# A change to a kernel

A Trainium2 kernel in raw Bass. Each change is traced through the code before it is run; then its result is given, and at the end why.

## The inputs

From the reference program:

~~~python
kernel_name = 'mk_gps_d1_gnn_r8_f9cb1d'
~~~

The reference program's inputs, by name, type and shape:

~~~text
x: float32 [1250, 1024]
src: int32 [40000]
dst: int32 [40000]
L0_gnn_W: float32 [1024, 1024]
L0_gnn_b: float32 [1024]
L0_mix_Wq: float32 [1024, 1024]
L0_mix_bq: float32 [1024]
L0_mix_Wk: float32 [1024, 1024]
L0_mix_bk: float32 [1024]
L0_mix_Wv: float32 [1024, 1024]
L0_mix_bv: float32 [1024]
L0_mix_Wo: float32 [1024, 1024]
L0_mix_bo: float32 [1024]
L0_ffn_clip_x: float32 [1]
L0_ffn_clip_down: float32 [1]
L0_ffn_w_gate: float32 [352, 1024]
L0_ffn_w_up: float32 [352, 1024]
L0_ffn_w_down: float32 [1024, 352]
~~~

## The kernel

This version passes the check below. Parts that the changes do not touch are left out, as marked.

~~~python
from contextlib import ExitStack
import concourse.bass as bass
from concourse import mybir
ALU = mybir.AluOpType
ACT = mybir.ActivationFunctionType
AX = mybir.AxisListType
F32 = mybir.dt.float32
F16 = mybir.dt.float16
BF16 = mybir.dt.bfloat16
I32 = mybir.dt.int32
U32 = mybir.dt.uint32
U16 = mybir.dt.uint16
I8 = mybir.dt.int8
P = 128
HALF = 512
N, D = 1250, 1024
T = -(-N // P)
LAST = N - (T - 1) * P
NP = T * P
K = D // P
# ... lines 21 to 23 left out
EC = 125
# ... lines 25 to 28 left out
G = 3
KV_GROUPS, LATE_GROUPS, Q_GROUPS = 4, 5, (16, 12)
GROUPS = T * KV_GROUPS + (T - 2) * LATE_GROUPS + sum(Q_GROUPS)
CP = GROUPS * G
FF = 352
FB = -(-FF // P)
FR = [min(P, FF - P * b) for b in range(FB)]
# ... lines 36 to 40 left out
NCH = [(0, 256), (256, 512), (768, 256), (1024, N - 1024)]
# ... lines 42 to 47 left out
def gps_layer(nc, x, src, dst, gnn_W, gnn_b, Wq, bq, Wk, bk, Wv, bv, Wo, bo,
              clip_x, clip_down, w_gate, w_up, w_down, out):
    with ExitStack() as ctx:
        def sb(name, shape, dt):
            return ctx.enter_context(nc.sbuf_tensor(name, shape, dt))
        def sems(*names):
            return {n: ctx.enter_context(nc.semaphore(n)) for n in names}
        bank = [ctx.enter_context(nc.psum_tensor(f"bank{i}", [P, HALF], F32)) for i in range(8)]
        proj, kv_acc, tp, agg = bank[0:2], bank[2:4], bank[4:6], bank[6:8]
        m_bank = tp + proj
        SLOT = K * HALF
        EXTRA = 8 * SLOT + 11 * D
        mem = sb("mem", [P, EXTRA + 2 * P + 1024 + 2 * D // 4 + FB * NP // 4], F32)
        def part(at, *dims, dt=F32):
            size = 1
            for d in dims:
                size *= d
            words = size * {F16: 2, BF16: 2, I8: 1}.get(dt, 4) // 4
            a = mem[:, at:at + words]
            if dt != F32:
                a = a.bitcast(dt)
            if len(dims) == 2:
                a = a.rearrange("p (a b) -> p a b", b=dims[1])
            if len(dims) == 3:
                a = a.rearrange("p (a b c) -> p a b c", b=dims[1], c=dims[2])
            return a
# ... lines 74 to 77 left out
        RAW = XIN + 2 * D
        w_raw = [part(0 if i == 1 else RAW, K, HALF) for i in range(8)]
        QT = RAW + SLOT
        qT = part(QT, T, 2 * K, P, dt=F16)
        k_t, v_t = [[part(QT + (2 * j + i) * HALF, HALF) for i in range(2)] for j in range(2)]
        bk_b, bv_b = [part(QT + 2 * D + i * D, D) for i in range(2)]
        e_src, e_dst = [part(QT + 4 * D + 3 * EC * i, 3, EC) for i in range(2)]
        e_tmp = part(QT + 4 * D + 6 * EC, 3, EC)
        bq_rows = part(QT + 6 * D, P)[0:K]
        XT = QT + T * D
# ... lines 88 to 100 left out
        at = 2 * D
# ... lines 102 to 104 left out
        at += FB * D // 2
        d_row = part(at, D)
        at += D
        ones_m = part(at, P)
        diag = part(at + P, 4, P)
        assert at + 5 * P <= 2 * SLOT
        C0 = XT
        H0 = 2 * SLOT
# ... lines 113 to 120 stand in the diff
        assert FB * NP * 3 // 2 + 4 * D <= T * D
        max_diag = part(EXTRA, 2, P)
        at = EXTRA + 2 * P
        q8 = [part(at + i * D // 4, D, dt=I8) for i in range(4)]
        at += D
        raw8 = [part(at + i * D // 4, D, dt=I8) for i in range(2)]
        at += 2 * D // 4
        h8 = part(at, FB, NP, dt=I8)
        counts = sb("counts", [P, NP * T], U16)
        keyT = sb("keyT", [P, CP + 2 * G], F32)
        loT = sb("loT", [P, CP + 2 * G], F32)
        base_row = sb("base_row", [1, CP], I32)
        iota_w = sb("iota_w", [P, G, WC], BF16)
        iota_p = sb("iota_p", [P, P], BF16)
        hot_dst_mem = sb("hot_dst", [P, D], BF16)
# ... lines 136 to 142 stand in the diff
        cols = sb("cols", [P, 256], F32)
        col_at = [0]
        def col(n=1):
# ... lines 146 to 151 left out
        mx, m_col, ones, s_d, rs_d, max_inv = col(T), col(), col(), col(), col(), col()
# ... lines 153 to 155 left out
        bq_c = sb("bq_c", [P, K], F32)
        clip = sb("clip", [P, 8], F32)
        flags = sb("flags", [1, 2], I32)
        ones_r = sb("ones_r", [1, P], F32)
# ... lines 160 to 166 stand in the diff
                  "m_hi", "m_lo", "max_col", "max_T")
        SB = sems("xb_in0", "xb_in1", "x_bias", "a_ready", "mix_full", "agg_full", "mix_moved", "agg_moved",
                  "b_var", "b_rstd", "b_max", "a_more", "a_more_used")
        SF = sems("raw_in0", "raw_in1", "wq_ready", "w16_ready", "wT_full", "wT_moved", "diag", "drow_full")
        SC = sems("clip_in", "c_step", "m_prev", "m_ready", "m_all", "exp", "silu_table", "h_max", "h_rs", "h_8", "hq_first", "d_row", "gus", "xn_columns", "affine", "q_ready", "qT_full",
# ... lines 172 to 189 left out
        def kv_halves(h, t, groups):
            half = 0 if isinstance(t, int) and (h, t) == (0, 2) else len(groups) // 2
            return groups[:half], groups[half:]
        def kv_groups(h, t, par):
            n, first = KV_GROUPS, (T * h + t - 2) * KV_GROUPS
            if h == 1 and not isinstance(t, int):
                n, first = LATE_GROUPS, T * KV_GROUPS + (t - 2) * LATE_GROUPS
            return [(first + i, (n * par + i) % 2) for i in range(n)]
        def q_groups(c, q, j):
            n = Q_GROUPS[c] // 8
            extra = Q_GROUPS[c] % 8 // 4
            first = T * KV_GROUPS + (T - 2) * LATE_GROUPS + sum(Q_GROUPS[:c]) + q * (Q_GROUPS[c] // 2)
            at = j * n + j // 2 * extra
            return [(first + at + i, (at + i) % 2) for i in range(n + extra * (j % 2))]
# ... lines 204 to 206 left out
        moves_of = [1 if kind == "gu" else 2 for kind, _, _ in pieces]
        UNIT = [(c, b) for c in range(len(NCH)) for b in range(FB)]
        HQ_PARTS = [(0, P), (P, P), (2 * P, 2 * P), (4 * P, 3 * P), (7 * P, 3 * P)]
        WEIGHTS_AFTER = {(1, K - 1): ((6, 0), (6, 1)), (2, 1): ((7, 0),), (2, 2): ((7, 1),)}
# ... lines 211 to 219 stand in the diff
        block = ctx.enter_context(nc.Block())
        @block.sync
        def _(sp):
# ... lines 223 to 251 stand in the diff
            load_w(2)
            load_x(3)
            for t in range(4, T):
                load_x(t, LAST if t == T - 1 else P)
            load_w(3)
            load_w(4)
            for i in (5, 6, 7):
                load_w(i)
            def load_wo(n):
                sp.dma_start(wo[n], Wo.rearrange("(k p) n -> p k n", p=P)[:, :, n * HALF:(n + 1) * HALF]).then_inc(SM[f"wo_in{n}"], 16)
            sp.wait_ge(SM["deg_full"], 1)
            sp.wait_ge(SM["max_col"], 1)
            load_wo(0)
            sp.wait_ge(S["g_full"], T)
            load_wo(1)
            sp.wait_ge(SM["prod_full"], PAIRS)
            sp.dma_start(gb_b, gnn_b.rearrange("(a n) -> a n", a=1).broadcast_to([P, D])).then_inc(SM["gb_in"], 16)
            sp.dma_start(x_t[0], x[0:P, :]).then_inc(SB["xb_in0"], 16)
            sp.dma_start(x_t[1], x[P:2 * P, :]).then_inc(SB["xb_in1"], 16)
            sp.wait_ge(SM["prod_full"], 2 * PAIRS)
            sp.dma_start(bo_b, bo.rearrange("(a n) -> a n", a=1).broadcast_to([P, D])).then_inc(SM["bo_in"], 16)
            def load_piece(i):
                kind, a, b = pieces[i]
                if i < 2:
                    sp.wait_ge(SM["prod_full"], 2 * PAIRS)
                else:
                    sp.wait_ge(SF["wq_ready"], i - 1)
                if kind == "gu":
                    sp.dma_start(raw[i % 2][0:FR[b], :], (w_gate, w_up)[a][b * P:b * P + FR[b], :]).then_inc(SF[f"raw_in{i % 2}"], 16)
# ... lines 281 to 285 left out
            for t in range(T - 2):
                for i in {6: (8, 9), 7: ()}.get(t, (t + 2,)):
                    load_piece(i)
                sp.wait_ge(SB["b_max"], t + 1)
                rows = LAST if t == T - 3 else P
                sp.dma_start(x_t[t % 2][0:rows, :], x[P * (t + 2):P * (t + 2) + rows, :]).then_inc(SB[f"xb_in{t % 2}"], 16)
            def store_out(t, rows):
                for n in range(2):
                    sp.wait_ge(SC[f"y_ready{n}"], t + 1)
                sp.dma_start(out[bass.ds(P * t, rows), :],
                             x2[0:rows, bass.ds(t, 1), :].rearrange("p a d -> p (a d)")).then_inc(SC["stored"], 16)
            with sp.Fori(0, T - 1) as t:
                store_out(t, P)
            store_out(T - 1, LAST)
            sp.wait_ge(SC["stored"], 16 * T)
# ... lines 301 to 307 stand in the diff
            pool.iota(iota_w[:, :, :], [[0, G], [1, WC]], base=0, channel_multiplier=0,
                      allow_small_or_imprecise_dtypes=True).then_inc(S["consts"], 1)
            pool.iota(iota_p[:, :], [[1, P]], base=0, channel_multiplier=0,
                      allow_small_or_imprecise_dtypes=True).then_inc(S["consts"], 1)
# ... lines 312 to 323 stand in the diff
                pool.wait_ge(S["adj_mm"], g + 1)
                pool.wait_ge(S["consts"], 3)
                one_hot_src(g + 2, i)
            pool.wait_ge(S["columns"], 2)
            pool.wait_ge(S["consts"], 3)
            one_hot_src(0, 0)
            one_hot_src(1, 1)
# ... lines 331 to 353 left out
            for t in range(T):
                s = slice(Y_DVE[t], D)
                pool.wait_ge(SC["y_moved"], 2 * t + 2)
                pool.wait_ge(S["consts"], 3)
                pool.tensor_tensor(x2[:, t, s], x2[:, t, s], y_t[t % 4][:, s], ALU.add).then_inc(SC["y_ready1"], 1)
        @block.tensor
        def _(pe):
            def transposes(t, par):
                pe.wait_ge(S["ln_done"], t + 1)
                for j in range(2):
                    if not (isinstance(t, int) and t == 0):
                        pe.wait_ge(S["xT_lo"], 2 * t + j - 1)
                        pe.wait_ge(S["xT_hi"], 2 * t + j - 1)
                    for k in range(4):
                        last = pe.transpose(tp[j][:, k * P:(k + 1) * P],
# ... lines 369 to 375 stand in the diff
                for c in range(G):
# ... lines 377 to 383 stand in the diff
                for at, (k, a, b) in enumerate(parts):
                    if fresh_x and (a, k) in ((0, 0), (0, 4), (1, 0), (1, 4)) and b == 0:
                        pe.wait_ge(S[("xT_hi", "xT_lo")[a]], 2 * t + k // 4 + 1)
                    if fresh_w and k in (0, 4) and a == 0:
                        pe.wait_ge(S[("w_hi", "w_lo")[b]], 2 * i + k // 4 + 1)
                    last = pe.matmul(o[:, :], xT[:, a * K + k, bass.ds(t * P, P)], w16[i][:, k, b, :],
# ... lines 390 to 395 stand in the diff
                s = T * h + t
                fixed = isinstance(t, int)
                rows = LAST if fixed and t == T - 1 else P
                pe.wait_ge(S["k_relu"], s + 1)
                pe.wait_ge(S["kv_evac"], 4 if fixed and s < 2 else 2 * s + 2)
                for p in range(4):
                    last = pe.matmul(kv_acc[h][:, p * P:(p + 1) * P], v_t[par][0:rows, p * P:(p + 1) * P],
                                     k_t[par][0:rows, p * P:(p + 1) * P], start=(fixed and t == 0 and p == 0),
                                     stop=(fixed and t == T - 1), skip_group_check=True)
# ... lines 405 to 412 stand in the diff
            transposes(2, 0)
            pe.wait_ge(S["kv_evac"], 2)
            node_unit(1, 1, proj[1], S["kv_full"])
# ... lines 416 to 418 left out
            for b, (c0, n) in enumerate(EB):
                pe.transpose(agg[0][0:EC, c0:c0 + n], e_dst[0:n, b, :], ident[0:n, 0:n])
# ... lines 421 to 423 left out
            pe.wait_ge(S["bias_in"], 48)
            pe.transpose(tp[0][:, C:C + K], bq_rows, ident[0:K, 0:K]).then_inc(S["edges_T"], 1)
            def tile(h, t, par, t2):
                s = T * h + t
                fixed = isinstance(t, int)
                beside_k, beside_v = kv_halves(h, t, kv_groups(h, t, par))
                pe.wait_ge(S["kv_evac"], 2 * s - 1)
# ... lines 431 to 437 left out
                if h == 0 and not (fixed and t == T - 1):
                    if fixed and t == 2:
                        pe.wait_ge(S["columns"], 5)
                    transposes(t + 1, 1 - par)
                pe.wait_ge(S["kv_evac"], 2 * s)
                node_unit(2 * h + 1, t, proj[1], S["kv_full"], beside_v, fresh_w=(h == 1 and fixed and t == 0))
            kv_tiles(pe, tile)
            def q_blocks(c, q):
                t0, n = QCH[c]
                for j in range(4):
                    if isinstance(q, int) and (c, q, j) == (0, 0, 1):
                        pe.wait_ge(S["kv_evac"], 4 * T)
                    pe.wait_ge(S["q_lo"], K * c + 4 * q + j + 1)
                    groups = q_groups(c, q, j) if c < 2 else []
                    for k in range(K):
                        for a, b in ((0, 0), (1, 0), (0, 1)):
                            w_q = w16_q[:, bass.ds(2 * K * q + 2 * k + b, 1), j * P:(j + 1) * P]
                            last = pe.matmul(proj[j % 2][:, 0:n * P], w_q.rearrange("p a n -> p (a n)"),
                                             xT[:, a * K + k, t0 * P:(t0 + n) * P],
                                             start=(k == 0 and a == b), stop=(k == K - 1 and b == 1))
                        if k == K - 1:
                            last.then_inc(S["q_full"], 1)
# ... lines 460 to 464 left out
            pe.wait_ge(S["kv_evac"], 4 * T - 1)
            pe.wait_ge(S["w_lo"], 12)
# ... lines 467 to 480 left out
            def g_tile(h, t, par):
                if not (isinstance(t, int) and h == 0):
                    pe.wait_ge(S["h_lo"], T * h + t - 1)
                node_unit(6 + h, t, proj[par], S["g_full"])
            pe.wait_ge(S["w_lo"], 14)
            pe.wait_ge(S["q_lo"], 3 * K + 1)
            g_tile(0, 0, 0)
            pe.wait_ge(SM["sources"], 1)
            for n in range(T):
                last = pe.matmul(agg[0][:, n:n + 1], sources[:, n * P:(n + 1) * P], ones, start=True, stop=True,
                                 skip_group_check=True)
            last.then_inc(SM["deg_full"], 1)
            pe.wait_ge(SM["max_col"], 1)
            pe.transpose(agg[1][0:1, 0:P], m_col, ident[:, :]).then_inc(SM["max_T"], 1)
            pe.wait_ge(S["q_lo"], 3 * K + 2)
            g_tile(0, 1, 1)
            pe.wait_ge(S["w_lo"], 16)
# ... lines 498 to 502 left out
            for n in range(2):
                pe.wait_ge(SM[f"wo_in{n}"], 16)
                for p in range(PAIRS):
# ... lines 506 to 508 left out
                    elif i == 2:
                        pe.wait_ge(S["h_lo"], 2 * T)
                    pe.matmul(m_bank[i % 4][:, :], kvs[:, p, :], wo[n][:, p, :], start=True,
                              stop=True).then_inc(SM["prod_full"], 1)
            def piece(i):
# ... lines 514 to 519 stand in the diff
                    n = FR[b]
                    for k in range(K):
                        last = pe.transpose(o[:, k * P:k * P + n], raw16[i % 2][0:n, k * P:(k + 1) * P], ident16[0:n, 0:n])
                else:
                    for j in range(FB):
                        n = FR[j]
                        for k in range(2):
                            last = pe.transpose(o[0:n, (2 * j + k) * P:(2 * j + k + 1) * P],
                                                raw16[i % 2][:, k * FF + j * P:k * FF + j * P + n], ident16[:, :])
                last.then_inc(SF["wT_full"], 1)
# ... lines 530 to 536 left out
            def tile_b(t, par, t2):
# ... lines 538 to 540 left out
                def aggregate(n, fresh):
                    for s, b in agg_matmuls:
                        last = pe.matmul(agg[n][:, :], a_t[par][:, s, :], h16[:, s, b * D + n * HALF:b * D + (n + 1) * HALF],
# ... lines 544 to 558 left out
                for n in range(2):
# ... lines 560 to 563 left out
                    for k in range(K):
                        for a, b in ((0, 0), (0, 1), (1, 0)):
                            q_k = qT[:, bass.ds(t, 1), a * K + k, :].rearrange("p a n -> p (a n)")
                            last = pe.matmul(proj[n][:, :], q_k, m16[b][:, k, n * HALF:(n + 1) * HALF],
                                             start=(k == 0 and a == b), stop=(k == K - 1 and a == 1))
                    last.then_inc(SB["mix_full"], 1)
# ... lines 570 to 578 left out
            pe.matmul(bank[2][:, P:P + LAST], ones_m[0:LAST, :], max_diag[0:LAST, 1, 0:LAST], start=True,
                      stop=True).then_inc(SC["m_all"], 1)
            def xq_tile(t):
                o = tp[t % 2][:, :].bitcast(BF16)
                pe.wait_ge(SC["q_ready"], t + 1)
# ... lines 584 to 590 stand in the diff
                (c0, w), n = NCH[c], FR[b]
                pair = (bank[0:2], bank[6:8])[u % 2]
                pe.wait_ge(SC["qT_moved"], -(-(c0 + w) // P))
                if u >= 2:
                    pe.wait_ge(SC["silu"], u - 1)
                    pe.wait_ge(SC["up_moved"], u - 1)
                for m in range(2):
                    for k in range(K):
                        last = pe.matmul(pair[m][0:n, 0:w], wguT[:, 2 * k + m, b * P:b * P + n],
                                         xqT[:, k, c0:c0 + w], start=(k == 0), stop=(k == K - 1))
                    last.then_inc(SC["gate_full"], 1)
# ... lines 602 to 606 left out
            for t in range(T):
# ... lines 608 to 611 left out
                for n in range(2):
                    if t >= 4:
                        pe.wait_ge(SC["y_moved"], 2 * t + n - 7)
                    for b in range(FB):
                        r = FR[b]
                        last = pe.matmul(y_bank[2 * (t % 4) + n][:, :], hq[0:r, b, t * P:(t + 1) * P],
                                         wdT[0:r, b, n * HALF:(n + 1) * HALF], start=(b == 0), stop=(b == FB - 1))
                    last.then_inc(SC["y_full"], 1)
        @block.scalar
        def _(act):
            def xT_high(t):
                for j in range(2):
                    act.wait_ge(S["xT_full"], 2 * t + j + 1)
                    act.wait_ge(S["consts"], 1)
                    act.activation(xT[:, 4 * j:4 * j + 4, bass.ds(t * P, P)], tp[j][:, :].rearrange("p (k n) -> p k n", n=P),
                                   ACT.Copy, scale=X_UP).then_inc(S["xT_hi"], 1)
            def weight_high(i, c):
                act.wait_ge(S[f"w_in{i}_{c}"], 16)
                if i == 2:
                    act.wait_ge(S["w_lo"], 4)
                elif i >= 4:
                    act.wait_ge(S["kv_full"], 4 * T if i >= 6 else 2 * T)
                act.activation(w16[i][:, 4 * c:4 * c + 4, 0, :], w_raw[i][:, 4 * c:4 * c + 4, :], ACT.Copy,
                               scale=W_UP).then_inc(S["w_hi"], 1)
            def relu_k(s, par):
                act.wait_ge(S["kv_evac"], s + 1 if isinstance(s, int) and s < 2 else 2 * s + 1)
                act.activation(k_t[par], k_t[par], ACT.Relu).then_inc(S["k_relu"], 1)
            weight_high(0, 0)
# ... lines 640 to 664 stand in the diff
                    act.activation(qT[:, t0:t0 + n, m, :], o.rearrange("p (t n) -> p t n", n=P),
                                   ACT.Copy).then_inc(S["q_hi"], 1)
                    for i in WEIGHTS_AFTER.get((c, m), ()):
                        weight_high(*i)
            act.wait_ge(SC["clip_in"], 32)
            act.activation(clip[:, 2:4], clip[:, 0:2], ACT.Exp, scale=-1.0).then_inc(SC["exp"], 1)
            for h in range(2):
                with act.Fori(0, T // 2) as t2:
                    for par in range(2):
                        t = 2 * t2 + par
                        act.wait_ge(S["g_full"], T * h + t + 1)
                        act.wait_ge(SM["dinv"], 3)
                        act.activation(h16[:, bass.ds(t, 1), h * HALF:(h + 1) * HALF].rearrange("p a n -> p (a n)"),
                                       proj[par][:, :], ACT.Copy, scale=dinv_up[:, bass.ds(t, 1)]).then_inc(S["h_hi"], 1)
            for i in range(2 * PAIRS):
                n, p = i // PAIRS, i % PAIRS
                act.wait_ge(SM["prod_full"], i + 1)
                act.activation(m16[0][:, p, n * HALF:(n + 1) * HALF], m_bank[i % 4][:, :], ACT.Copy).then_inc(SM["m_hi"], 1)
            act.wait_ge(SC["c_step"], 1)
            def piece16(i):
                rows, columns = (FR[pieces[i][2]], D) if pieces[i][0] == "gu" else (P, 2 * FF)
# ... lines 686 to 707 left out
            for j in range(2):
                act.activation(d_row[:, j * HALF:(j + 1) * HALF], kv_acc[j][:, :], ACT.Copy).then_inc(SC["d_row"], 1)
            act.activation(clip[:, 7:8], clip[:, 6:7], ACT.Silu).then_inc(SC["silu_table"], 1)
            def affine(t):
                if t >= 4:
                    act.wait_ge(SC["q_ready"], t - 3)
                act.activation(q8[t % 4], x2[:, t, :], ACT.Identity, bias=xn_shift[:, t:t + 1],
                               scale=xn_scale[:, t:t + 1]).then_inc(SC["affine"], 1)
            def xq_tile(t):
                act.wait_ge(SC["qT_full"], t + 1)
# ... lines 718 to 725 stand in the diff
                act.wait_ge(SC["gate_full"], 2 * u + 1)
                if u == 0:
                    act.wait_ge(SC["gus"], 1)
                if u >= 2:
                    act.wait_ge(SC["up_moved"], u - 1)
                act.activation(sg[0:n, u % 2, 0:w], (bank[0], bank[6])[u % 2][0:n, 0:w], ACT.Silu,
# ... lines 732 to 740 stand in the diff
                act.wait_ge(SC["h_8"], i + 1)
                act.activation(hq[:, :, c0:c0 + w], h8[:, :, c0:c0 + w], ACT.Copy).then_inc(SC["hq"], 1)
        @block.vector
        def _(dve):
            steps = [0]
            def step(ins):
                steps[0] += 1
                ins.then_inc(S["dve_step"], 1)
                dve.wait_ge(S["dve_step"], steps[0])
            def deviation(n, par, n2):
                x_n = x_in[par]
                dve.wait_ge(S[f"x_in{par}"], 16 * n2 + 16)
                for h in range(2):
                    dve.bn_stats(stats[:, h, :], x_n[:, h * HALF:(h + 1) * HALF]).then_inc(S["ln_step"], 1)
                dve.drain()
                dve.bn_aggr(mv, stats[:, :, :].rearrange("p a b -> p (a b)")).then_inc(S["ln_step"], 1)
                dve.wait_ge(S["ln_step"], 3 * n + 3)
                dve.tensor_scalar(var_eps, mv[:, 1:2], EPS, None, ALU.add).then_inc(S["var_ready"], 1)
            def normalise(n, par):
                dve.wait_ge(S["rstd_ready"], n + 1)
                dve.tensor_scalar(x_in[par], x_in[par], mv[:, 0:1], rstd, ALU.subtract, ALU.mult).then_inc(S["ln_done"], 1)
            def layernorm(n, par, n2):
                deviation(n, par, n2)
                normalise(n, par)
# ... lines 765 to 770 left out
            def weight_low(i, c):
                dve.wait_ge(S["w_hi"], 2 * i + 1 + c)
                s = slice(4 * c, 4 * c + 4)
                dve.scalar_tensor_tensor(w16[i][:, s, 1, :], w_raw[i][:, s, :], W_UP, w16[i][:, s, 0, :], ALU.mult,
                                         ALU.subtract).then_inc(S["w_lo"], 1)
            def kv_evac(h, t, j, par):
                s = T * h + t
                o, b = ((k_t, bk_b), (v_t, bv_b))[j]
                if isinstance(t, int) and s < 2:
                    dve.wait_ge(S["kv_full"], 2 * j + s + 1)
                    dve.wait_ge(S["bias_in"], 48)
                    acc = proj[s]
                else:
                    if j == 0:
                        dve.wait_ge(S["kv_done"], s - 1)
                    dve.wait_ge(S["kv_full"], 2 * s + j + 1)
                    acc = proj[j]
                dve.scalar_tensor_tensor(o[par], acc[:, :], 1.0 / (X_UP * W_UP), b[:, h * HALF:(h + 1) * HALF],
                                         ALU.mult, ALU.add).then_inc(S["kv_evac"], 1)
# ... lines 790 to 792 left out
            for c, value in ((ones, 1.0), (exponent, -0.5), (half_neg, -0.5)):
                step(dve.memset(c, value))
            step(dve.memset(ones_r[:, :], 1.0))
            step(dve.memset(keyT[:, C:], -1.0))
            step(dve.memset(loT[:, C:], 0.0))
            step(dve.memset(base_row[:, C:], 0))
            dve.nop().then_inc(SC["c_step"], 1)
# ... lines 800 to 815 stand in the diff
            step(dve.tensor_reduce(e_min[:, 0:3], dst_i, AX.X, ALU.min))
            step(dve.tensor_reduce(e_span[:, 0:3], dst_i, AX.X, ALU.max))
            step(dve.tensor_tensor(e_span[:, 0:3], e_span[:, 0:3], e_min[:, 0:3], ALU.subtract))
            step(dve.tensor_tensor(e_dst, dst_i, lowest, ALU.subtract))
            step(dve.tensor_scalar(tile_i, src_i, 7, None, ALU.logical_shift_right))
            step(dve.scalar_tensor_tensor(e_dst, e_dst, float(T), tile_i, ALU.mult, ALU.add))
# ... lines 822 to 838 stand in the diff
            dve.tensor_copy(loT[0:EC, 0:C], agg[1][0:EC, 0:C]).then_inc(S["columns"], 1)
            dve.tensor_copy(keyT[0:EC, 0:C], agg[0][0:EC, 0:C]).then_inc(S["columns"], 1)
            dve.tensor_copy(bq_c[:, :], tp[0][:, C:C + K]).then_inc(S["columns"], 1)
            dve.tensor_reduce(flags[:, 0:1], tp[1][0:1, 0:C], AX.X, ALU.max).then_inc(S["columns"], 1)
            dve.wait_ge(S["columns"], 5)
            def one_hot_dst(g, i):
                key = keyT[0:EC, bass.ds(g * G, G)].rearrange("p (g a) -> p g a", a=1).broadcast_to([EC, G, WC])
                dve.tensor_tensor(hot_dst[0:EC, i], iota_w[0:EC], key, ALU.is_equal).then_inc(S["hot_dst_ready"], 1)
            def count(g, i):
                dve.wait_ge(S["adj_mm"], g + 1)
                _, starts = nc.values_load_multi_w_load_instructions(
                    base_row[0:1, bass.ds(g * G, G)], engines=[mybir.EngineType.DVE], min_val=0, max_val=(N - 1) * T,
                    skip_runtime_bounds_check_because="base_row is clamped to these bounds")
                for k in range(G):
                    c, at = g * G + k, starts[k]
# ... lines 854 to 861 left out
            def tile(h, t, par, t2):
                fixed = isinstance(t, int)
                beside_k, beside_v = kv_halves(h, t, kv_groups(h, t, par))
# ... lines 865 to 886 left out
            def q_low(c, m, acc):
                t0, n = QCH[c]
                dve.wait_ge(S["q_hi"], K * c + m + 1)
                high, low = [qT[:, t0:t0 + n, bass.ds(m + a * K, 1), :] for a in range(2)]
                dve.tensor_tensor(low, acc[:, 0:n * P].rearrange("p (t a n) -> p t a n", a=1, n=P), high,
                                  ALU.subtract).then_inc(S["q_lo"], 1)
            for c in range(2):
                with dve.Fori(0, 2) as q:
                    for j in range(4):
                        for g, i in q_groups(c, q, j):
                            count(g, i)
                        q_low(c, 4 * q + j, proj[j % 2])
                for i in LOWS_AFTER.get((c, K - 1), ()):
                    weight_low(*i)
            for m in range(4):
                q_low(2, m, proj[m % 2])
# ... lines 903 to 909 stand in the diff
                    dve.drain()
                    dve.tensor_scalar(keyT[0:EC, :], keyT[0:EC, :], float(-WC), None, ALU.add)
                    dve.tensor_scalar(base_row[:, :], base_row[:, :], float(WC), float(N * T), ALU.add, ALU.min)
                    dve.drain()
                    with dve.Fori(0, C) as c:
                        dve.tensor_scalar(hot_dst[0:EC, 0, 0, :], iota_w[0:EC, 0, :], keyT[0:EC, bass.ds(c, 1)],
# ... lines 916 to 918 left out
                        at = dve.value_load(base_row[0:1, bass.ds(c, 1)], min_val=0, max_val=N * T)
# ... lines 920 to 924 left out
            dve.wait_ge(S["w_lo"], 16)
# ... lines 926 to 942 left out
            dve.wait_ge(S["kv_done"], 2 * T)
# ... lines 944 to 995 left out
            def tile_b(t, par, t2):
# ... lines 997 to 1052 left out
                if t == T - 2:
                    dve.drain()
                    step(dve.tensor_reduce(m_col, mx[:, 0:T - 1], AX.X, ALU.max))
                    dve.tensor_scalar(max_diag[:, 0, :], ident[:, :], m_col, None, ALU.mult).then_inc(SC["m_prev"], 1)
            over_tiles(tile_b)
            def broadcast_max(i, columns):
                dve.wait_ge(SC["m_all"], i + 1)
                step(dve.tensor_reduce(m_col, bank[2][:, 0:columns], AX.X, ALU.max))
                step(dve.reciprocal(max_inv, m_col))
            dve.wait_ge(SB["b_max"], T)
            broadcast_max(0, P + LAST)
# ... lines 1064 to 1076 stand in the diff
                c, b = UNIT[u]
                (c0, w), n = NCH[c], FR[b]
                dve.wait_ge(SC["up_moved"], u + 1)
                dve.tensor_reduce(mh[0:n, u:u + 1], hT[0:n, b, c0:c0 + w], AX.X, ALU.max,
                                  apply_absolute_value=True).then_inc(SC["h_max"], 1)
            def up(u):
                c, b = UNIT[u]
                (c0, w), n = NCH[c], FR[b]
                if u == 0:
                    dve.wait_ge(SC["gus"], 1)
                dve.wait_ge(SC["gate_full"], 2 * u + 2)
                dve.wait_ge(SC["silu"], u + 1)
# ... lines 1089 to 1098 stand in the diff
            step(dve.tensor_reduce(m_col, mh, AX.X, ALU.max))
            dve.tensor_scalar(max_diag[:, 0, :], ident[:, :], m_col, None, ALU.mult).then_inc(SC["m_ready"], 1)
            broadcast_max(1, P)
# ... lines 1102 to 1106 left out
            for t in range(T):
# ... lines 1108 to 1115 left out
                dve.wait_ge(SC["y_moved"], 2 * t + (1 if Y_DVE[t] <= HALF else 2))
# ... lines 1117 to 1134 left out
~~~

## The check

Each version is built for the chip and then run in the instruction-level simulator with its race detector on. The run must end, and the outputs must be finite and agree with the reference within bounds. A version can fail by a data race, a semaphore race, a deadlock, NaN or inf, wrong values, a read of memory that it has not written, or a refusal by the build. The simulator fills memory that was never written with NaN and refuses most reads of bytes that still belong to an earlier tile. The race detector takes semaphore waits and drains, with what follows from them, as order. Queue order serves between TensorE's matmuls and transposes, except in the row-tile case below; on another engine it does not order a compute instruction's write after an earlier compute instruction's read, whatever the distance. It also counts as data races, when nothing orders them, two engines on one PSUM bank and 32-partition quadrant, reads included; two matmuls from different row tiles of one tiling mode into one bank and quadrant; and two Pool instructions in which different Q7 cores both read or both write the same 16 partitions, the cores being counted from each operand's start partition. A wait on an engine's compute instruction covers its earlier compute instructions. Most reads of SBUF or PSUM bytes last written under another tensor's name are refused, padding included.

## Change 1, to the kernel above

~~~diff
--- before.py
+++ after.py
@@ -113,8 +113,8 @@
         xqT = part(C0, K, NP, dt=BF16)
         C0 += K * NP // 2
         sg = part(C0, 2, HALF)
-        q16 = [part(C0 + 3 * D + i * D // 2, D, dt=BF16) for i in range(2)]
-        assert C0 + 4 * D <= XT + T * D
+        q16 = [part(C0 + D + i * D // 2, D, dt=BF16) for i in range(4)]
+        assert C0 + 3 * D <= XT + T * D
         hT = part(H0, FB, NP)
         hq = part(H0 + FB * NP, FB, NP, dt=BF16)
         y_t = [part(H0 + FB * NP * 3 // 2 + i * D, D) for i in range(4)]
@@ -136,7 +136,8 @@
         hot_dst = hot_dst_mem[:, 0:2 * G * WC].rearrange("p (i g w) -> p i g w", i=2, g=G)
         raw16 = [part(XT + 2 * SLOT + T * P, D, dt=BF16), hot_dst_mem[:, :]]
         hot_src = sb("hot_src", [P, 2, G, P], BF16)
-        src_col = sb("src_col", [P, 2, G], F32)
+        src_col = sb("src_col", [P, 2, G - 1], F32)
+        src_gap = sb("src_gap", [P, 2, P], BF16)
         ident = sb("ident", [P, P], F32)
         ident16 = sb("ident16", [P, P], BF16)
         stats = sb("stats", [P, 2, 6], F32)
@@ -160,7 +161,7 @@
         S = sems("consts", "pool_step", "edges_in", "bias_in", "x_in0", "x_in1", "dve_step",
                  *[f"w_in{i}_{c}" for i in range(8) for c in range(2)], "ln_step", "var_ready", "rstd_ready", "edges_ready",
                  "edges_T", "columns", "scratch_set", "ln_done", "xT_full", "xT_hi", "xT_lo", "w_hi", "w_lo", "kv_full", "kv_evac",
-                 "k_relu", "kv_done", "q_full", "q_relu", "q_hi", "q_lo", "g_full", "h_hi", "h_lo", "hot_dst_ready",
+                 "k_relu", "kv_done", "q_full", "src_gap", "hot_src_act", "counts_diag", "q_relu", "q_hi", "q_lo", "g_full", "h_hi", "h_lo", "hot_dst_ready",
                  "hot_src_ready", "adj_mm", "adj_added", "counts_set")
         SE = sems("e_hot", "e_mm")
         SM = sems("wo_in0", "wo_in1", "gb_in", "bo_in", "kvs", "sources", "deg_full", "deg_ready", "dinv", "prod_full",
@@ -211,9 +212,12 @@
         LOWS_AFTER = {(1, K - 1): ((6, 0),), (2, 0): ((6, 1),), (2, 1): ((7, 0),), (2, 2): ((7, 1),)}
         Q = [("q", t) for t in range(T)]
         U = [("u", u) for u in range(len(UNIT))]
-        PE_FFN = Q[:2] + U[:1] + Q[2:4] + U[1:2] + Q[4:5] + U[2:3] + Q[5:6] + U[3:4] + Q[6:7] + U[4:5] + Q[7:8] + U[5:7] + Q[8:9] + U[7:8] + Q[9:] + U[8:]
-        DVE_FFN = Q[:4] + U[:1] + Q[4:5] + U[1:2] + Q[5:6] + U[2:3] + Q[6:7] + U[3:4] + Q[7:8] + U[4:5] + Q[8:9] + U[5:6] + Q[9:] + U[6:]
-        AFFINE_AFTER = {0: 5, 2: 7, 4: 9}
+        PE_FFN = (Q[:2] + U[:1] + Q[2:4] + U[1:2] + Q[4:6] + U[2:4] + Q[6:7] + U[4:5] + Q[7:8] + U[5:7] + Q[8:9] + U[7:8]
+                  + Q[9:] + U[8:])
+        DVE_FFN = (Q[:4] + U[:1] + Q[4:5] + U[1:2] + Q[5:6] + U[2:3] + Q[6:7] + U[3:4] + Q[7:8] + U[4:6] + Q[8:9] + U[6:7]
+                   + Q[9:] + U[7:])
+        AFFINE_AFTER = {("u", 2): 7, ("u", 4): 9}
+        ON_ACT = (1, 7, 9)
         def weights_beside(h, t):
             return {(0, T - 2): 2, (0, T - 1): 3, (1, 0): 4, (1, 1): 5}.get((h, t)) if isinstance(t, int) else None
         y_bank = bank[0:2] + bank[6:8] + bank[2:6]
@@ -223,29 +227,32 @@
             halves = [(w, h) for h, ws in ((0, (Wk, Wv)), (1, (Wk, Wv)), (0, (Wq,)), (1, (Wq,)), (0, (gnn_W,)), (1, (gnn_W,)))
                       for w in ws]
             def load_w(i):
-                w, h = halves[i]
                 for c in range(2):
-                    if i >= 2:
-                        sp.wait_ge(S["w_lo"], c + 1 if i == 2 else 2 * i - 1 + c)
-                    sp.dma_start(w_raw[i][:, 4 * c:4 * c + 4, :],
-                                 w.rearrange("(k p) n -> p k n", p=P)[:, 4 * c:4 * c + 4, h * HALF:(h + 1) * HALF]
-                                 ).then_inc(S[f"w_in{i}_{c}"], 16)
+                    sp.wait_ge(S["w_lo"], c + 1 if i == 2 else 2 * i - 1 + c)
+                    load_half(i, c)
             def load_x(t, rows=P):
                 if t >= 2:
                     sp.wait_ge(S["xT_full"], 2 * t - 2)
                 sp.dma_start(x_in[t % 2][0:rows, :], x[t * P:t * P + rows, :]).then_inc(S[f"x_in{t % 2}"], 16)
+            def load_half(i, c):
+                w, h = halves[i]
+                sp.dma_start(w_raw[i][:, 4 * c:4 * c + 4, :],
+                             w.rearrange("(k p) n -> p k n", p=P)[:, 4 * c:4 * c + 4, h * HALF:(h + 1) * HALF]
+                             ).then_inc(S[f"w_in{i}_{c}"], 16)
             load_x(0)
-            load_w(0)
+            load_half(0, 0)
             load_x(1)
+            load_half(0, 1)
+            load_half(1, 0)
+            load_half(1, 1)
+            for b_sb, b in ((bk_b, bk), (bv_b, bv)):
+                sp.dma_start(b_sb, b.rearrange("(a n) -> a n", a=1).broadcast_to([P, D])).then_inc(S["bias_in"], 16)
+            sp.dma_start(bq_rows, bq.rearrange("(k p) -> k p", p=P)).then_inc(S["bias_in"], 16)
             sp.wait_ge(S["scratch_set"], 2)
             for e, a in ((e_dst.bitcast(I32), dst), (e_src.bitcast(I32), src)):
                 ev = a.rearrange("(c e) -> c e", e=EC)
                 sp.dma_start(e[:, 0:2, 0:EC], ev[0:2 * P].rearrange("(b p) e -> p b e", p=P)).then_inc(S["edges_in"], 16)
                 sp.dma_start(e[0:EB[2][1], 2, 0:EC], ev[2 * P:C]).then_inc(S["edges_in"], 16)
-            load_w(1)
-            for b_sb, b in ((bk_b, bk), (bv_b, bv)):
-                sp.dma_start(b_sb, b.rearrange("(a n) -> a n", a=1).broadcast_to([P, D])).then_inc(S["bias_in"], 16)
-            sp.dma_start(bq_rows, bq.rearrange("(k p) -> k p", p=P)).then_inc(S["bias_in"], 16)
             for i, factor in enumerate((clip_x, clip_down)):
                 sp.dma_start(clip[:, i:i + 1], factor.rearrange("(a n) -> a n", a=1).broadcast_to([P, 1])).then_inc(SC["clip_in"], 16)
             load_x(2)
@@ -301,7 +308,6 @@
         @block.gpsimd
         def _(pool):
             pool.memset(ident[:, :], 0.0).then_inc(S["pool_step"], 1)
-            pool.memset(counts[:, :].bitcast(U32), 0).then_inc(S["counts_set"], 1)
             pool.wait_ge(S["pool_step"], 1)
             pool.affine_select(out=ident[:, :], in_=ident[:, :], compare_op=ALU.not_equal, fill=1.0, base=0,
                                pattern=[[-1, P]], channel_multiplier=1).then_inc(S["consts"], 1)
@@ -312,12 +318,26 @@
             def inverse_deviation(n):
                 pool.wait_ge(S["var_ready"], n + 1)
                 pool.tensor_tensor(rstd, var_eps, exponent, ALU.pow).then_inc(S["rstd_ready"], 1)
-            for n in range(4):
-                inverse_deviation(n)
+            inverse_deviation(0)
+            inverse_deviation(1)
+            pool.wait_ge(S["ln_done"], 2)
+            words = counts[:, :].bitcast(U32)
+            for i in range(5):
+                n = NP * T // 10
+                pool.memset(words[:, i * n:(i + 1) * n], 0).then_inc(S["counts_set"], 1)
+            pool.wait_ge(S["consts"], 3)
+            pool.wait_ge(S["counts_set"], 5)
+            by_node = counts[:, :].rearrange("p (n s) -> p s n", s=T)
+            for t in range(T):
+                r = P if t < T - 1 else LAST
+                pool.tensor_copy(by_node[:, t, t * P:t * P + r], ident[:, 0:r]).then_inc(S["counts_diag"], 1)
+            pool.tensor_copy(ident16[:, :], ident[:, :]).then_inc(S["counts_diag"], 1)
+            inverse_deviation(2)
+            inverse_deviation(3)
             def one_hot_src(g, i):
-                pool.tensor_copy(src_col[0:EC, i, :], loT[0:EC, bass.ds(g * G, G)])
+                pool.tensor_copy(src_col[0:EC, i, :], loT[0:EC, bass.ds(g * G, G - 1)])
                 pool.drain()
-                for c in range(G):
+                for c in range(G - 1):
                     pool.tensor_scalar(hot_src[0:EC, i, c, :], iota_p[0:EC, :], src_col[0:EC, i, c:c + 1], None,
                                        ALU.is_equal).then_inc(S["hot_src_ready"], 1)
             def after_group(g, i):
@@ -369,7 +389,8 @@
                                             x_in[par][:, (4 * j + k) * P:(4 * j + k + 1) * P], ident[:, :])
                     last.then_inc(S["xT_full"], 1)
             def count_group(g, i):
-                pe.wait_ge(S["hot_src_ready"], G * (g + 1))
+                pe.wait_ge(S["hot_src_ready"], (G - 1) * (g + 1))
+                pe.wait_ge(S["hot_src_act"], g + 1)
                 pe.wait_ge(S["hot_dst_ready"], g + 1)
                 if not (isinstance(g, int) and g < 2):
                     pe.wait_ge(S["adj_added"], G * (g - 1))
@@ -377,7 +398,7 @@
                     last = pe.matmul(agg[i][:, c * WC:(c + 1) * WC], hot_src[0:EC, i, c, :], hot_dst[0:EC, i, c, :],
                                      start=(c == 0), stop=True, skip_group_check=True)
                 last.then_inc(S["adj_mm"], 1)
-            def node_unit(i, t, o, signal, groups=(), fresh_x=False, fresh_w=False):
+            def node_unit(i, t, o, signal, groups=(), fresh_x=False, fresh_w=False, next_x=None):
                 parts = [(k, a, b) for k in range(K) for a, b in ((0, 0), (0, 1), (1, 0))]
                 if fresh_x or fresh_w:
                     parts = [(k, a, b) for a, b in ((0, 0), (1, 0), (0, 1)) for k in range(K)]
@@ -390,6 +411,8 @@
                                      start=(at == 0), stop=(at == len(parts) - 1))
                     if at == len(parts) - 1:
                         last.then_inc(signal, 1)
+                    if next_x and at + 1 == 2 * K:
+                        transposes(*next_x)
                     if at + 1 in GROUP_AT[len(groups)]:
                         count_group(*groups[GROUP_AT[len(groups)].index(at + 1)])
             def kv_product(h, t, par):
@@ -405,8 +428,7 @@
                 last.then_inc(S["kv_done"], 1)
             pe.wait_ge(S["consts"], 1)
             transposes(0, 0)
-            node_unit(0, 0, proj[0], S["kv_full"], fresh_x=True, fresh_w=True)
-            transposes(1, 1)
+            node_unit(0, 0, proj[0], S["kv_full"], fresh_x=True, fresh_w=True, next_x=(1, 1))
             node_unit(0, 1, proj[1], S["kv_full"], fresh_x=True)
             pe.wait_ge(S["kv_evac"], 1)
             node_unit(1, 0, proj[0], S["kv_full"], fresh_w=True)
@@ -514,6 +536,8 @@
                 kind, a, b = pieces[i]
                 o = tp[i % 2][:, :].bitcast(BF16)
                 pe.wait_ge(SF["w16_ready"], i + 1)
+                if i == 0:
+                    pe.wait_ge(S["counts_diag"], T + 1)
                 if i >= 2:
                     pe.wait_ge(SF["wT_moved"], sum(moves_of[:i - 1]))
                 if kind == "gu":
@@ -584,7 +608,7 @@
                 if t >= 2:
                     pe.wait_ge(SC["qT_moved"], t - 1)
                 for k in range(K):
-                    last = pe.transpose(o[:, k * P:(k + 1) * P], q16[t % 2][:, k * P:(k + 1) * P], ident16[:, :])
+                    last = pe.transpose(o[:, k * P:(k + 1) * P], q16[t % 4][:, k * P:(k + 1) * P], ident16[:, :])
                 last.then_inc(SC["qT_full"], 1)
             def gate_up(u):
                 c, b = UNIT[u]
@@ -640,25 +664,48 @@
             xT_high(0)
             weight_high(0, 1)
             weight_high(1, 0)
+            weight_high(1, 1)
             xT_high(1)
-            weight_high(1, 1)
             relu_k(0, 0)
             relu_k(1, 1)
             xT_high(2)
+            def one_hot_src(g, i):
+                act.activation(src_gap[0:EC, i, :], iota_p[0:EC, :], ACT.Abs, bias=loT[0:EC, bass.ds(g * G + G - 1, 1)],
+                               scale=-1.0).then_inc(S["src_gap"], 1)
+                act.wait_ge(S["src_gap"], g + 1)
+                act.activation(hot_src[0:EC, i, G - 1, :], src_gap[0:EC, i, :], ACT.Relu, bias=ones[0:EC],
+                               scale=-1.0).then_inc(S["hot_src_act"], 1)
+            def after_group(g, i):
+                act.wait_ge(S["adj_mm"], g + 1)
+                one_hot_src(g + 2, i)
+            act.wait_ge(S["columns"], 2)
+            act.wait_ge(S["consts"], 3)
+            act.wait_ge(SC["c_step"], 1)
+            one_hot_src(0, 0)
+            one_hot_src(1, 1)
             def tile(h, t, par, t2):
                 fixed = isinstance(t, int)
+                beside_k, beside_v = kv_halves(h, t, kv_groups(h, t, par))
                 i = weights_beside(h, t)
+                for g in beside_k:
+                    after_group(*g)
                 relu_k(T * h + t, par)
                 if h == 0 and not (fixed and t == T - 1):
                     xT_high(t + 1)
                 if i:
                     weight_high(i, 0)
+                for g in beside_v[:-1]:
+                    after_group(*g)
+                if i:
                     weight_high(i, 1)
+                after_group(*beside_v[-1])
             kv_tiles(act, tile)
             act.wait_ge(S["kv_done"], 2 * T)
             for c, (t0, n) in enumerate(QCH):
                 for m in range(K):
                     o = proj[m % 2][:, 0:n * P]
+                    for g, i in q_groups(c, m // 4, m % 4) if c < 2 else ():
+                        after_group(g, i)
                     act.wait_ge(S["q_full"], K * c + m + 1)
                     act.activation(o, o, ACT.Relu, bias=bq_c[:, m:m + 1], scale=1.0 / (X_UP * W_UP)).then_inc(S["q_relu"], 1)
                     act.wait_ge(S["q_relu"], K * c + m + 1)
@@ -718,8 +765,6 @@
                 act.activation(xqT[:, :, t * P:(t + 1) * P],
                                tp[t % 2][:, :].bitcast(BF16).rearrange("p (k n) -> p k n", n=P),
                                ACT.Copy).then_inc(SC["qT_moved"], 1)
-                if t in AFFINE_AFTER:
-                    affine(AFFINE_AFTER[t])
             def silu(u):
                 c, b = UNIT[u]
                 w, n = NCH[c][1], FR[b]
@@ -732,9 +777,10 @@
                                scale=gus[0:n, b:b + 1]).then_inc(SC["silu"], 1)
             act.wait_ge(SC["xn_columns"], 1)
             affine(1)
-            affine(3)
             for what, i in PE_FFN:
                 xq_tile(i) if what == "q" else silu(i)
+                if (what, i) in AFFINE_AFTER:
+                    affine(AFFINE_AFTER[what, i])
             act.wait_ge(SC["h_rs"], 1)
             for i, (c0, w) in enumerate(HQ_PARTS[1:]):
                 act.activation(h8[:, :, c0:c0 + w], hT[:, :, c0:c0 + w], ACT.Copy, scale=rs_d).then_inc(SC["h_8"], 1)
@@ -800,16 +846,15 @@
             dve.nop().then_inc(S["q_lo"], 2)
             dve.nop().then_inc(SB["a_more_used"], 1)
             layernorm(0, 0, 0)
+            deviation(1, 1, 0)
+            weight_low(0, 0)
+            normalise(1, 1)
             xT_low(0)
-            weight_low(0, 0)
-            layernorm(1, 1, 0)
             weight_low(0, 1)
+            weight_low(1, 0)
             xT_low(1)
+            weight_low(1, 1)
             kv_evac(0, 0, 0, 0)
-            weight_low(1, 0)
-            weight_low(1, 1)
-            layernorm(2, 0, 1)
-            kv_evac(0, 1, 0, 1)
             dve.wait_ge(S["edges_in"], 64)
             dst_i, src_i, tile_i = e_dst.bitcast(I32), e_src.bitcast(I32), e_tmp.bitcast(I32)
             lowest = e_min[:, 0:3].rearrange("p (b a) -> p b a", a=1).broadcast_to([P, 3, EC])
@@ -822,17 +867,15 @@
             step(dve.tensor_scalar(tile_i, src_i, P - 1, None, ALU.bitwise_and))
             step(dve.tensor_copy(e_src, tile_i))
             dve.nop().then_inc(S["edges_ready"], 1)
+            layernorm(2, 0, 1)
+            kv_evac(0, 1, 0, 1)
             kv_evac(0, 0, 1, 0)
             xT_low(2)
             layernorm(3, 1, 1)
-            dve.wait_ge(S["counts_set"], 1)
+            kv_evac(0, 1, 1, 1)
+            dve.wait_ge(S["counts_diag"], T)
             dve.wait_ge(S["consts"], 3)
             by_node = counts[:, :].rearrange("p (n s) -> p n s", s=T)
-            for t in range(T):
-                r = P if t < T - 1 else LAST
-                step(dve.tensor_copy(by_node[:, t * P:t * P + r, t], ident[:, 0:r]))
-            step(dve.tensor_copy(ident16[:, :], ident[:, :]))
-            kv_evac(0, 1, 1, 1)
             dve.wait_ge(S["edges_T"], 1)
             dve.tensor_scalar(base_row[:, 0:C], tp[0][0:1, 0:C], float(T), float((N - 1) * T), ALU.mult,
                               ALU.min).then_inc(S["columns"], 1)
@@ -903,7 +946,7 @@
                 for i in LOWS_AFTER.get((2, m), ()):
                     weight_low(*i)
             dve.wait_ge(S["adj_added"], CP)
-            dve.wait_ge(S["hot_src_ready"], G * (GROUPS + 2))
+            dve.wait_ge(S["hot_src_ready"], (G - 1) * (GROUPS + 2))
             span = dve.value_load(flags[0:1, 0:1], min_val=0, max_val=N)
             with dve.If(span >= W):
                 with dve.Fori(1, WINDOWS) as k:
@@ -1064,13 +1107,13 @@
             step(dve.tensor_scalar(xn, ln, max_inv, clip[:, 6:7], ALU.mult, ALU.mult))
             dve.nop().then_inc(SC["xn_columns"], 1)
             def xq_tile(t):
-                if t % 2 == 0:
+                if t in ON_ACT:
+                    dve.wait_ge(SC["affine"], ON_ACT.index(t) + 1)
+                else:
                     step(dve.tensor_scalar(q8[t % 4], x2[:, t, :], xn_scale[:, t:t + 1], xn_shift[:, t:t + 1], ALU.mult, ALU.add))
-                else:
-                    dve.wait_ge(SC["affine"], t // 2 + 1)
-                if t >= 2:
-                    dve.wait_ge(SC["qT_full"], t - 1)
-                dve.tensor_copy(q16[t % 2], q8[t % 4]).then_inc(SC["q_ready"], 1)
+                if t >= 4:
+                    dve.wait_ge(SC["qT_full"], t - 3)
+                dve.tensor_copy(q16[t % 4], q8[t % 4]).then_inc(SC["q_ready"], 1)
             xq_tile(0)
             dve.tensor_scalar(gus, wsc[:, 0:2 * FB], m_col, clip[:, 4:5], ALU.mult, ALU.mult).then_inc(SC["gus"], 1)
             def h_max(u):
@@ -1089,10 +1132,7 @@
                 dve.scalar_tensor_tensor(hT[0:n, b, c0:c0 + w], (bank[1], bank[7])[u % 2][0:n, 0:w],
                                          gus[0:n, FB + b:FB + b + 1], sg[0:n, u % 2, 0:w], ALU.mult,
                                          ALU.mult).then_inc(SC["up_moved"], 1)
-                if u > 0:
-                    h_max(u - 1)
-                if u == len(UNIT) - 1:
-                    h_max(u)
+                h_max(u)
             for what, i in DVE_FFN[1:]:
                 xq_tile(i) if what == "q" else up(i)
             dve.wait_ge(SC["h_max"], len(UNIT))
~~~

### Trace

1. The hunks in order:
- `q16` grows from two to four buffers at `C0 + D`.
- `src_col` shrinks to `G - 1`, and `src_gap` is new.
- Semaphores `src_gap`, `hot_src_act` and `counts_diag` are added.
- `PE_FFN`, `DVE_FFN`, `AFFINE_AFTER` and `ON_ACT` give a new schedule.
- SP loads weight halves and biases before the edges.
- Pool zeroes `counts` in five parts, writes the diagonals and `ident16`, and makes two one-hots per group.
- PE gains waits on `hot_src_act` and `counts_diag`, transposes inside a node unit, and `q16[t % 4]`.
- ACT makes the third one-hot of each group.
- DVE has a reordered start, a new `xq_tile` and an immediate `h_max`.

2. Does `q16` fit? `xqT` takes K*NP/2 = 5120 words and `sg` takes 1024 = D. The new buffers cover C0+D to C0+3D. If `C0` starts at XT, as `C0 = XT` prints, that is XT+6144 to XT+8192, below the asserted XT+10240. Bytes there belonged to earlier phases (probably `m16`, whose placement is left out). The first write, in `xq_tile(0)`, follows `dve.wait_ge(SB["b_max"], T)` and the broadcast maximum, so the mix matmuls of every tile have ended. `xqT` already overlays the same range family at this point.

3. SP start. `load_half(0, *)` and `load_half(1, *)` go to RAW and to offset 0, which are disjoint. `load_w(2)` waits `w_lo` 1 and 2, the last readers of RAW (`weight_low` itself waits for `w_hi`). `load_w(3)` waits 5 and 6. The biases occupy QT+2D to QT+4D. The edges occupy QT+4D to QT+4D+1125, and `bq_rows` is at QT+6D. What `scratch_set` covers is left out; the printed layouts do not overlap the early loads.

4. DVE start. `deviation(1, 1, 0)` now directly follows `normalise(0)`. Can `bn_aggr` overwrite `mv` while `normalise(0)` still reads it? `dve.drain()` stands before `bn_aggr`, so that read is over. Pool rewrites `rstd` only after `var_ready` 2, which is later than the drain. `var_eps` was read by Pool before `rstd_ready` 1, which DVE has waited for. `normalise(1)` after `weight_low(0,0)` sees `mv` through the `ln_step` 6 wait.

5. PE and ACT start. In `node_unit(0,0)` the transposes of tile 1 come after 16 parts, needing `ln_done` 2 and `xT_lo`/`xT_hi` 1 and 2. DVE gives `normalise(1)`, then `xT_low(0)`, with `w_hi` 1 needed before. The remaining b=1 parts wait `w_lo` 1 and 2, and `weight_low(0,1)` is next on DVE. ACT does highs (0,1), (1,0), (1,1), then `xT_high(1)`; its DMAs have no PE dependency. The transposes write banks 4 and 5, while the accumulation is in bank 0, so the zero region the Trainium skill's PSUM page describes is not shared. `kv_evac` order stays K0, K1, V0, V1, matching `kv_full` 1 to 4. No cycle appears.

6. Pool. `n = NP * T // 10` = 1280 words, five parts = 6400 words = 12800 u16, the whole of `counts`. It waits `counts_set` 5 before the diagonals, and `consts` 3 covers `ident`. `"p (n s) -> p s n"` at `[:, t, t*P:t*P+r]` names the same elements as the removed DVE copies, and the ten copies are disjoint. All operands start at partition 0, so Q7 ownership agrees. DVE waits `counts_diag` 10; PE waits 11 for `ident16`. Pool blocks on `ln_done` 2, which needs from Pool only the first two inverse deviations, already served. `inverse_deviation(2)` is asked for after that.

7. ACT one-hot value: Abs(-iota + lo) is a whole number up to 127, exact in bf16. Relu(1 - gap) is 1 at equality and 0 elsewhere. Biases are [125,1] pointers: `loT` after `columns` 2 (its own increment), `ones` after `c_step` 1. Largest column: g = GROUPS+1 = 109, 109*3+2 = 329, inside CP+6 = 330; the tail was set by `memset(loT[:, C:], 0.0)`. Abs and Relu are filler functions in every table set by the skill's ScalarE page.

8. Is `src_gap` or `hot_src` overwritten too early? Within a group, Relu waits `src_gap` g+1. Group g+2 waits `adj_mm` g+1; PE's matmul had waited `hot_src_act` g+1, so Relu g ended before it. Pool writes c = 0, 1 and ACT writes c = 2, which are separate bytes. Counts: PE needs (G-1)*(g+1) from Pool, and the final DVE wait is 2*110 = 220, equal to Pool's total.

9. Can ACT's group waits deadlock? In a tile, groups k0, k1 run in PE's K unit, v0, v1 in the V unit. v0 needs after_group(k0), issued before `relu_k`. `xT_high(t+1)` follows the K unit and comes before the v waits. Next k0 needs after_group(v0). `weight_high(i,1)` now follows v0; whether DVE asks for its low half before v0's one-hot is left out (the DVE tile is unprinted). v0's `hot_dst` needs only count(k0). In Q with c=0, block m has two groups, fed by block m-1's; ACT did those before that block's ReLU. With c=1, `at` is 0, 1, 3, 4: six per half, 12 in all, and parities match since 80 and 96 are even.

10. FFN buffers. At t>=4, `q16[t % 4]` waits `qT_full` t-3, which is transpose t-4. Does the DVE write of `q8[t%4]` follow the copy t-4? t=4: steps at tiles 2 and 3 lie between. t=5: step at 2. t=6: step at 3. t=8: step at 5. Each step waits its own completion, covering earlier reads. `affine(7)` waits `q_ready` 4 (copy 3), `affine(9)` waits 6 (copy 5). The `affine` counts 1, 2, 3 match `ON_ACT.index(t) + 1`.

11. FFN order. u3 needs `qT_moved` 6, with q4 and q5 before u2. u6 needs 8, with q7 before u5. u9 needs 10. DVE q5 precedes up(2), so PE can pass q5 to u2. DVE q7 needs `affine` 2, after silu(2), which needs `gate_full` 5 and `up_moved` 1. PE u4 needs `up_moved` 3, done before DVE q6. PE u6 needs 5, and q8 follows it, while DVE issues q8 before up(6). u7 needs 6 and u8 needs 7, both available. DVE q9 waits `affine` 3, posted after silu(4). No loop of waits forms. `h_max(u)` waits `up_moved` u+1 for its own input, and 12 increments result.

12. Nothing printed fails. The riskiest new access is ACT's write of `hot_src[..., G - 1, :]` and of `src_gap`, closed by `act.wait_ge(S["adj_mm"], g + 1)` with PE's wait on `hot_src_act`. What remains uncertain is the unprinted DVE tile order and the scratch extent. The forecast is a pass.

Verdict before the run: it passes the check (chance of passing: 83 in 100).

### Result

The version passed the check. It also gave the right result on a Trainium2 chip.

## Why change 1 passed

A near version failed with a data race:

~~~text
RaceCondition: Single-core race (core 0)
WRITE(mem) without proper synchronization with prior op WRITE(mem) which is Activation instruction #390, but this WRITE is only synchronized with Activation instructions through #389.
Prior Instruction I-7498 : ACT Activation out=[dt.int8@mem_set+180224:[[187136, 128], [1, 1024]]] in=[dt.float32@mem_set+24576:[[46784, 128], [1, 1024]], dt.float32@cols_set+58:[[256, 128], [1, 1]], dt.float32@cols_set+48:[[256, 128], [1, 1]], 0] func=ActivationFunctionType.Identity  update:S[affine]++1
[cut]
~~~

From that version to this one:

~~~diff
--- before.py
+++ after.py
@@ -778,5 +778,4 @@
             act.wait_ge(SC["xn_columns"], 1)
             affine(1)
-            affine(3)
             for what, i in PE_FFN:
                 xq_tile(i) if what == "q" else silu(i)
~~~

The delicate place is who fills each `q8` slot. `ON_ACT = (1, 7, 9)` gives tile 3 to DVE, whose `xq_tile(3)` runs `step(dve.tensor_scalar(q8[t % 4], ...))`. Now ACT issues only `affine(1)` before the loop, then 7 and 9 through `AFFINE_AFTER`.

The near version also issued `affine(3)`. The message puts that write at byte 180224. `q8` starts at word 44032 + 256 = 44288, byte 177152, and each slot is 1024 bytes, so 180224 is `q8[3]`. The other write is likely DVE's for tile 3, since the message names only the ACT instruction. DVE had waited only for `affine` 1, in tile 1, which likely covers #389, `affine(1)`. #390 is then `affine(3)`, and nothing on DVE waited for it. The extra increment would also have shifted the count, so the wait for tile 7 at `affine` 2 could be met by `affine(3)`.

Without that line, slot 3 has one writer per tile. DVE writes and copies tile 3. ACT writes tile 7 only after `act.wait_ge(SC["q_ready"], t - 3)`, value 4, which is the copy of tile 3. DVE copies tile 7 after `affine` 2. The rule, that writes by two engines to the same bytes need a semaphore order, comes from the message and the check; the Trainium skill's overview also calls unsynced access a hazard.

The trace in hindsight. Step 10 decided it: `affine(7)` waits `q_ready` 4, and the `affine` counts 1, 2, 3 match `ON_ACT.index(t) + 1`. It did not spell out that tile 3 has DVE as its sole writer, which is where the near version broke. Step 12 called the `hot_src` and `src_gap` writes riskiest; the near run shows trouble in `q8` instead. Step 9 is too general: `kv_halves` gives tile (0, 2) no group in its K unit and four in its V unit, and a tile with `LATE_GROUPS` = 5 has two and three, so the k0 after it needs after_group(v1); the waits still close there. Steps 2, 3, 5 and 9 touch left-out lines: the earlier use of the `q16` bytes, the extent behind `scratch_set`, the body of `xT_low`, and the DVE tile order. The pass settles the doubts of steps 3 and 9 for the simulator, and the chip run gave the right result.

To carry over. When tiles of a rotating buffer move from one engine to another, list the writer of every tile on both engines, including calls issued before the loop. Then match each semaphore value to the exact increment it is meant to stand for.
